# A change to a kernel

A Trainium2 kernel in raw Bass. Each change is traced through the code before it is run; then its result is given, and at the end why.

## The inputs

The reference program's inputs, by name, type and shape:

~~~text
L0_attn_x: float32 [2, 1024, 256]
L0_attn_W_in: float32 [1344, 256]
L0_attn_conv_w: float32 [768, 4]
L0_attn_dt_bias: float32 [64]
L0_attn_A_log: float32 [64]
L0_attn_D: float32 [64]
L0_attn_norm_w: float32 [512]
L0_attn_W_out: float32 [256, 512]
L0_ffn_w_gate: float32 [256, 8]
L0_ffn_w_gate_up: float32 [8, 256, 256]
L0_ffn_w_down: float32 [8, 128, 256]
L0_ffn_w_sh_gate_up: float32 [256, 1024]
L0_ffn_w_sh_down: float32 [512, 256]
L1_attn_w_qkv: float32 [768, 256]
L1_attn_b_qkv: float32 [768]
L1_attn_w_out: float32 [256, 256]
L1_attn_b_out: float32 [256]
L1_ffn_w1: float32 [1024, 256]
L1_ffn_b1: float32 [1024]
L1_ffn_w2: float32 [256, 1024]
L1_ffn_b2: float32 [256]
L2_attn_ln_scale: float32 [256]
L2_attn_ln_bias: float32 [256]
L2_attn_mix_k: float32 [256]
L2_attn_mix_v: float32 [256]
L2_attn_mix_r: float32 [256]
L2_attn_time_first: float32 [256]
L2_attn_time_decay: float32 [256]
L2_attn_Wk: float32 [256, 256]
L2_attn_Wv: float32 [256, 256]
L2_attn_Wr: float32 [256, 256]
L2_attn_Wo: float32 [256, 256]
L2_ffn_wq_gate: int32 [704, 256]
L2_ffn_s_gate: float32 [704]
L2_ffn_wq_up: int32 [704, 256]
L2_ffn_s_up: float32 [704]
L2_ffn_wq_down: int32 [256, 704]
L2_ffn_s_down: float32 [256]
L3_attn_ln1_g: float32 [256]
L3_attn_ln1_b: float32 [256]
L3_attn_ln2_g: float32 [256]
L3_attn_ln2_b: float32 [256]
L3_attn_tm_g: float32 [256]
L3_attn_tm_b: float32 [256]
L3_attn_time_decay: float32 [256]
L3_attn_time_first: float32 [256]
L3_attn_Wk: float32 [256, 256]
L3_attn_Wv: float32 [256, 256]
L3_attn_Wr: float32 [256, 256]
L3_attn_Wo: float32 [256, 256]
L3_attn_bo: float32 [256]
L3_attn_cm_g: float32 [256]
L3_attn_cm_b: float32 [256]
L3_attn_Wck: float32 [256, 1024]
L3_attn_Wcv: float32 [1024, 256]
L3_attn_Wcr: float32 [256, 256]
L3_ffn_router_weight: float32 [8, 256]
L3_ffn_router_bias: float32 [8]
L3_ffn_gate_up_proj: float32 [8, 256, 512]
L3_ffn_gate_up_proj_bias: float32 [8, 512]
L3_ffn_down_proj: float32 [8, 256, 256]
L3_ffn_down_proj_bias: float32 [8, 256]
~~~

## The kernel

This version passes the check below. Parts that the changes do not touch are left out, as marked.

~~~python
from contextlib import ExitStack
import concourse.bass as bass
from concourse import mybir
from concourse.alu_op_type import AluOpType as ALU
F32 = mybir.dt.float32
I32 = mybir.dt.int32
ACT = mybir.ActivationFunctionType
AX = mybir.AxisListType
P = 128
BATCH, SEQ, DIM = 2, 1024, 256
TOKENS = BATCH * SEQ
TILES = TOKENS // P
GROUP = 512
GT = GROUP // P
HALVES = SEQ // GROUP
DK = DIM // P
# ... lines 17 to 21 left out
SHARED = 4
# ... lines 23 to 32 left out
    at, found = 0, {}
# ... lines 34 to 40 left out
class Event:
    def __init__(self, sem, per, credit=0, base=0):
        self.sem, self.per, self.credit, self.base = sem, per, credit, base
    def grant(self, eng):
        eng.sem_inc(self.sem, self.credit)
    def done(self, trip, n=None):
        n = self.per - 1 if n is None else n
        return self.base + self.credit + trip * self.per + n + 1
    def room(self, trip, n=0):
        return self.base + trip * self.per + n + 1
# ... lines 51 to 54 left out
    def wait_room(self, pe, trip, n):
        pe.wait_ge(self.freed.sem, self.freed.room(trip, n))
    def wait_filled(self, eng, trip, n):
        eng.wait_ge(self.filled.sem, self.filled.done(trip, n))
# ... lines 59 to 63 left out
def layer0(nc, mem, ctx, io):
    sb, ps, sem = mem.scoped(ctx, "l0")
    RING = 4
    x, ident, ones = mem.x, mem.ident, mem.ones
    col, row = mem.col, mem.l0_row
    w = mem.l0
    before = sb("before", [P, 1, P])
    after = sb("after", [P, P])
    lower = mem.lower
    exp_a = sb("exp_a", [P, HEADS])
    stats = sb("stats", [P, TILES, 6])
    moments = sb("moments", [P, TILES, 2])
    rstd = sb("rstd", [P, TILES])
    xnT = sb("xnT", [P, DK, GROUP])
# ... lines 78 to 80 left out
    hT = sb("hT", [P, L0_UNITS, GROUP])
# ... lines 82 to 101 left out
    xn = r[:, 0:2, :, :].rearrange("p a h i -> p (a h i)").rearrange("p (t d) -> p t d", t=GT)
    sg = e[:, 0:2, :, :].rearrange("p a h i -> p a (h i)")
# ... lines 104 to 109 left out
    bank = [ps(f"l0_b{i}", [P, GROUP]) for i in range(8)]
# ... lines 111 to 123 left out
    moments_ready = Event(sem("l0_moments_ready"), 1)
    rstd_ready = Event(sem("l0_rstd_ready"), 1)
    xn_ready = Event(sem("l0_xn_ready"), 1)
# ... lines 127 to 132 left out
    silu_ready = Event(sem("l0_silu_ready"), L0_UNITS)
# ... lines 134 to 171 left out
    def _(pe):
        def mm(out, lhsT, rhs, start=True, stop=True, **kw):
            return nc.tensor.matmul(out, lhsT, rhs, start=start, stop=stop, **kw)
        def down(g, n):
# ... lines 176 to 194 left out
        with pe.Fori(0, BATCH) as b:
            with pe.Fori(0, HALVES) as half:
# ... lines 197 to 209 left out
                for t in range(GT):
                    for k in range(DK):
                        xt = xnT[:, k, t * P:(t + 1) * P]
                        mm(bank[7][:, 8 * t:8 * t + 8], xt, w.router[:, k, :], k == 0, k == DK - 1)
                    for k in range(DK):
                        xt = xnT[:, k, t * P:(t + 1) * P]
# ... lines 216 to 250 left out
                def b_and_cb(c):
                    tok = slice(c * P, (c + 1) * P)
# ... lines 253 to 264 left out
                for c in range(NCH):
                    tok = slice(c * P, (c + 1) * P)
# ... lines 267 to 382 left out
    def _(pool):
# ... lines 384 to 393 left out
        with pool.Fori(0, BATCH) as b:
            with pool.Fori(0, HALVES) as half:
                g = b * HALVES + half
                pool.wait_ge(a_ready.sem, a_ready.done(g))
                def out_scale(c):
                    pool.wait_ge(ssq_ready.sem, ssq_ready.done(g, c))
                    nc.gpsimd.tensor_tensor(yr[:, 1:2], yr[:, 0:1], mem.neg_half[:, 0:1], ALU.pow).then_inc(
# ... lines 401 to 415 left out
    def _(dve):
        def down_add(g, n):
# ... lines 418 to 420 left out
            for i, t in enumerate(tiles):
                xt = x[:, g * GT + t, :]
                scale = comb[:, t, u - SHARED:u - SHARED + 1] if u >= SHARED else 1.0
# ... lines 424 to 430 left out
        def out_add(g, c):
            dve.drain()
            dve.wait_ge(yr_ready.sem, yr_ready.done(g, c))
            xt = x[:, g * GT + c, :]
# ... lines 435 to 450 left out
        dve.wait_ge(mem.x_ready, 16 * (TILES // GT))
# ... lines 452 to 457 left out
        nc.vector.tensor_scalar(moments[:, :, 1], moments[:, :, 1], 1e-5, None, ALU.add).then_inc(
            moments_ready.sem, 1)
        dve.wait_ge(rstd_ready.sem, 1)
        with dve.Fori(0, BATCH) as b:
# ... lines 462 to 464 left out
            with dve.Fori(0, HALVES) as half:
# ... lines 466 to 470 left out
                last.then_inc(xn_ready.sem, 1)
# ... lines 472 to 519 left out
                for u in range(L0_UNITS):
# ... lines 521 to 523 left out
                    dve.wait_ge(silu_ready.sem, silu_ready.done(g, u))
                    nc.vector.tensor_tensor(hT[:, u, :], sg[:, u % 2, :], bank[5][:, :], ALU.mult).then_inc(
# ... lines 526 to 551 left out
                def finish_y(c):
                    tok = slice(c * P, (c + 1) * P)
# ... lines 554 to 560 left out
                    nc.vector.tensor_tensor(yg[:, :, :], yg[:, :, :], zs[:, :, tok], ALU.mult).then_inc(
# ... lines 562 to 603 left out
class Jobs:
# ... lines 605 to 619 left out
    def bank(self, job):
        return self.banks[:, self.place[job][0], :]
    def wait_room(self, pe, trip, job):
        b, n = self.place[job]
        pe.wait_ge(self.freed[b].sem, self.freed[b].room(trip, n))
    def fill(self, last, job):
        last.then_inc(self.filled[self.place[job][0]].sem, 1)
    def wait_filled(self, eng, trip, job):
        b, n = self.place[job]
        eng.wait_ge(self.filled[b].sem, self.filled[b].done(trip, n))
    def free(self, last, job):
        last.then_inc(self.freed[self.place[job][0]].sem, 1)
HB_TILES = SEQ // P
FFN_BLK = 8
BIT_EPS = 1e-8
def layer1(nc, mem, ctx, io):
    sb, ps, sem = mem.scoped(ctx, "l1")
    x, ident, ones, col, row, w = mem.x, mem.ident, mem.ones, mem.col, mem.row, mem.l1
    stats = sb("stats", [P, GT, 6])
    moments = sb("moments", [P, GT, 2])
    rstd = sb("rstd", [P, GT])
    xn = sb("xn", [P, GT, DIM])
    xnT = sb("xnT", [P, DK, GROUP])
# ... lines 643 to 645 left out
    hT = sb("hT", [P, FFN_BLK, GROUP])
# ... lines 647 to 658 left out
    at = 0
# ... lines 660 to 677 left out
    jobs = Jobs(mem, banks, BATCH, order)
    moments_ready = Event(sem("l1_moments_ready"), HALVES)
    rstd_ready = Event(sem("l1_rstd_ready"), HALVES)
    xn_ready = Event(sem("l1_xn_ready"), HALVES)
# ... lines 682 to 686 left out
    h_ready = Event(sem("l1_h_ready"), FFN_BLK * HALVES)
# ... lines 688 to 701 left out
    def _(pe):
        def mm(out, lhsT, rhs, start=True, stop=True):
            return nc.tensor.matmul(out, lhsT, rhs, start=start, stop=stop)
# ... lines 705 to 708 left out
        with pe.Fori(0, BATCH) as b:
            for hf in range(HALVES):
                pe.wait_ge(xn_ready.sem, xn_ready.done(b, hf))
# ... lines 712 to 714 left out
                        last = nc.tensor.transpose(jobs.bank(("xnT", hf, k))[:, t * P:(t + 1) * P],
                                                   xn[:, t, k * P:(k + 1) * P], ident[:, :])
# ... lines 717 to 740 left out
                pe.wait_ge(h_ready.sem, h_ready.done(b, (hf + 1) * FFN_BLK - 1))
# ... lines 742 to 790 left out
    def _(act):
        with act.Fori(0, BATCH) as b:
            for hf in range(HALVES):
                half = slice(hf * GROUP, (hf + 1) * GROUP)
                jobs.wait_filled(act, b, ("xnT", hf, 1))
                nc.scalar.activation(xnT[:, 1, :], jobs.bank(("xnT", hf, 1)), ACT.Copy).then_inc(xnT_act.sem, 1)
                jobs.free(act.drain(), ("xnT", hf, 1))
                for name, dst, base in (("k", kT, 2), ("q", qT, 0)):
                    for m in range(DK):
                        jobs.wait_filled(act, b, (name, hf, m))
                        nc.scalar.activation(dst[:, m, half], jobs.bank((name, hf, m)), ACT.Identity,
                                             bias=col("b_qkv", base + m)).then_inc(kq_ready.sem, 1)
                        jobs.free(act.drain(), (name, hf, m))
                for f in range(FFN_BLK):
                    jobs.wait_filled(act, b, ("f", hf, f))
                    nc.scalar.activation(hT[:, f, :], jobs.bank(("f", hf, f)), ACT.Gelu,
                                         bias=col("b1", f)).then_inc(h_ready.sem, 1)
                    jobs.free(act.drain(), ("f", hf, f))
            def turn(qt):
                jobs.wait_filled(act, b, ("t", qt, 1))
                if qt % GT == 0 and qt > 0:
                    jobs.wait_filled(act, b, ("c", qt // GT - 1, 1))
                at = (qt % GT) * P
                nc.scalar.activation(pT[:, GT:, at:at + P],
                                     jobs.bank(("t", qt, 1)).rearrange("p (t q) -> p t q", t=GT),
                                     ACT.Copy).then_inc(pT_act.sem, 1)
                jobs.free(act.drain(), ("t", qt, 1))
            def context(hf):
                for k in range(DK):
                    jobs.wait_filled(act, b, ("c", hf, k))
                    nc.scalar.activation(cT[:, k, :], jobs.bank(("c", hf, k)), ACT.Copy).then_inc(c_ready.sem, 1)
                    jobs.free(act.drain(), ("c", hf, k))
            for qt in range(HB_TILES):
# ... lines 824 to 831 left out
                for i in range(2):
                    jobs.free(act.drain(), ("s", qt, i))
# ... lines 834 to 840 left out
    def _(pool):
# ... lines 842 to 844 left out
        with pool.Fori(0, BATCH) as b:
            for hf in range(HALVES):
                pool.wait_ge(moments_ready.sem, moments_ready.done(b, hf))
                nc.gpsimd.tensor_tensor(rstd[:, :], moments[:, :, 1], mem.neg_half[:, 0:GT], ALU.pow).then_inc(
                    rstd_ready.sem, 1)
                pool.wait_ge(xn_ready.sem, xn_ready.done(b, hf))
                xg = x[:, bass.ds(b * HB_TILES + hf * GT, GT), :]
                nc.gpsimd.tensor_tensor(xg, xg, spread(bias_row[:, :], 1, GT), ALU.add).then_inc(bias_added.sem, 1)
    @block.vector
    def _(dve):
# ... lines 855 to 877 left out
        with dve.Fori(0, BATCH) as b:
            for hf in range(HALVES):
# ... lines 880 to 886 left out
                nc.vector.tensor_scalar(moments[:, :, 1], moments[:, :, 1], 1e-5, None, ALU.add).then_inc(
                    moments_ready.sem, 1)
                dve.wait_ge(rstd_ready.sem, rstd_ready.done(b, hf))
# ... lines 890 to 892 left out
                last.then_inc(xn_ready.sem, 1)
                jobs.wait_filled(dve, b, ("xnT", hf, 0))
                nc.vector.tensor_copy(xnT[:, 0, :], jobs.bank(("xnT", hf, 0))).then_inc(xnT_dve.sem, 1)
                jobs.free(dve.drain(), ("xnT", hf, 0))
                for t in range(GT // 2):
# ... lines 898 to 902 left out
                    jobs.free(dve.drain(), ("v", hf, t))
                dve.wait_ge(bias_added.sem, bias_added.done(b, hf))
                for t in range(GT // 2):
                    jobs.wait_filled(dve, b, ("d", hf, t))
                    xt = x[:, bass.ds(t0 + 2 * t, 2), :]
                    last = nc.vector.tensor_tensor(xt, xt, jobs.bank(("d", hf, t)).rearrange(
                        "p (t d) -> p t d", t=2), ALU.add)
                    jobs.free(last, ("d", hf, t))
            def turn(qt):
                jobs.wait_filled(dve, b, ("t", qt, 0))
                if qt % GT == 0 and qt > 0:
                    jobs.wait_filled(dve, b, ("c", qt // GT - 1, 1))
                at = (qt % GT) * P
                nc.vector.tensor_copy(pT[:, 0:GT, at:at + P],
                                      jobs.bank(("t", qt, 0)).rearrange("p (t q) -> p t q", t=GT)).then_inc(
                    pT_dve.sem, 1)
                jobs.free(dve.drain(), ("t", qt, 0))
            def project(hf):
# ... lines 921 to 923 left out
                for t in range(GT // 2):
                    jobs.wait_filled(dve, b, ("o", hf, t))
                    for i in range(2):
                        xt = x[:, b * HB_TILES + hf * GT + 2 * t + i, :]
                        last = nc.vector.scalar_tensor_tensor(
                            out=xt, in0=jobs.bank(("o", hf, t))[:, i * DIM:(i + 1) * DIM],
                            scalar=rsum[:, 2 * t + i:2 * t + i + 1], in1=xt, op0=ALU.mult, op1=ALU.add)
                    jobs.free(last, ("o", hf, t))
            for qt in range(HB_TILES):
# ... lines 933 to 939 left out
                if qt > 0:
                    turn(qt - 1)
                if qt % GT == 0 and qt > 0:
                    project(qt // GT - 1)
            turn(HB_TILES - 1)
            project(HALVES - 1)
            dve.drain()
QH = 704
Q_BLK = -(-QH // P)
ZERO_POINT = 128.0
P_START = 1.0 - 1e30
def q_rows(u):
    return min(P, QH - u * P)
# ... lines 953 to 961 stand in the diff
    keep = sb("keep", [P, 3, DK])
    part = sb("part", [P, DK, GROUP])
    x2 = part[:, :, :].rearrange("p a n -> p (a n)").rearrange("p (t d) -> p t d", t=GT)
# ... lines 965 to 976 left out
    e2v = xn[:, :, :].rearrange("p t d -> p (t d)").rearrange("p (a n) -> p a n", a=DK)
    rw = c2v
# ... lines 979 to 992 stand in the diff
    skip_added = Event(sem("l2_skip_added"), 1)
    mix_ready = Event(sem("l2_mix_ready"), 3)
# ... lines 995 to 1002 left out
    silu_ready = Event(sem("l2_silu_ready"), Q_BLK)
    h_ready = Event(sem("l2_h_ready"), Q_BLK, credit=2)
# ... lines 1005 to 1012 left out
    def _(pe):
        def mm(out, lhsT, rhs, start=True, stop=True):
            return nc.tensor.matmul(out, lhsT, rhs, start=start, stop=stop)
        def turn(g, name, src):
            for k in range(DK):
                jobs.wait_room(pe, g, (name, k))
                for t in range(GT):
                    last = nc.tensor.transpose(jobs.bank((name, k))[:, t * P:(t + 1) * P],
                                               src[:, t, k * P:(k + 1) * P], ident[:, :])
                jobs.fill(last, (name, k))
        pe.wait_ge(weights_ready, 1)
# ... lines 1024 to 1034 stand in the diff
                        for k in range(DK):
# ... lines 1036 to 1061 stand in the diff
        act.wait_ge(mem.col_ready, 16)
        nc.scalar.activation(wdec[:, :], mem.cols[:, COL_AT["time_decay"]:COL_AT["time_decay"] + DK],
                             ACT.Exp).then_inc(decay_exp, 1)
# ... lines 1065 to 1078 stand in the diff
                        nc.scalar.activation(dst[:, n, :], jobs.bank((name, n)), ACT.Copy).then_inc(kvr_ready.sem, 1)
                        jobs.free(act.drain(), (name, n))
                for n in range(DK):
                    jobs.wait_filled(act, g, ("r", n))
                    nc.scalar.activation(rr[:, n, :], jobs.bank(("r", n)), ACT.Sigmoid).then_inc(kvr_ready.sem, 1)
                    jobs.free(act.drain(), ("r", n))
# ... lines 1085 to 1109 stand in the diff
                    arg_pool.sem, 1)
                pool.wait_ge(q_ready.sem, q_ready.done(g))
                nc.gpsimd.tensor_tensor(e1[:, :, :], pmax[:, :, 0:GROUP], q[:, :, :], ALU.subtract).then_inc(
                    arg_pool.sem, 1)
                pool.wait_ge(exp_ready.sem, exp_ready.done(g, 2))
                nc.gpsimd.tensor_tensor(e2v[:, :, :], e2[:, :, :], vv[:, :, :], ALU.mult).then_inc(e2v_ready.sem, 1)
    @block.vector
# ... lines 1117 to 1122 stand in the diff
        for lo, hi, rows in ((0, Q_BLK - 1, P), (Q_BLK - 1, Q_BLK, q_rows(Q_BLK - 1))):
            d = w.down[0:rows, lo:hi, :]
            nc.vector.tensor_scalar(d, d.bitcast(I32), ZERO_POINT, None, ALU.subtract)
        dve.wait_ge(mem.row_ready, 16)
        dve.drain()
        for lo, hi, rows in ((0, Q_BLK - 1, P), (Q_BLK - 1, Q_BLK, q_rows(Q_BLK - 1))):
            d = w.down[0:rows, lo:hi, :]
            nc.vector.tensor_tensor(d, d, spread(row("s_down"), 1, hi - lo)[0:rows], ALU.mult)
        dve.drain().then_inc(weights_ready, 1)
        mix0 = COL_AT["mix_k"]
        nc.vector.tensor_scalar(keep[:, :, :].rearrange("p a b -> p (a b)"), mem.cols[:, mix0:mix0 + 3 * DK],
                                -1.0, 1.0, ALU.mult, ALU.add)
        dve.wait_ge(decay_exp, 1)
        nc.vector.tensor_scalar(wdec[:, :], wdec[:, :], -1.0, None, ALU.mult)
        dve.drain()
        with dve.Fori(0, BATCH) as b:
            nc.vector.memset(x2T[:, :, 0:1], 0.0)
            nc.vector.memset(pmax[:, :, 0:1], P_START)
            nc.vector.memset(num[:, :, 0:1], 0.0)
            nc.vector.memset(den[:, :, 0:1], 0.0)
# ... lines 1143 to 1167 stand in the diff
                jobs.free(dve.drain(), ("x2T", 0))
                dve.wait_ge(xT_act.sem, xT_act.done(g))
                for i, name in enumerate(("mix_k", "mix_v", "mix_r")):
                    for k in range(DK):
                        nc.vector.tensor_scalar(part[:, k, :], x2T[:, k, 0:GROUP], keep[:, i, k:k + 1], None, ALU.mult)
                    dve.drain()
                    for k in range(DK):
                        last = nc.vector.scalar_tensor_tensor(out=mixed[:, i, k, :], in0=x2T[:, k, 1:],
                                                              scalar=col(name, k), in1=part[:, k, :],
# ... lines 1177 to 1183 stand in the diff
                                                 initial=pmax[:, k, 0:1], op0=ALU.add, op1=ALU.max)
                dve.drain().then_inc(max_ready.sem, 1)
                for k in range(DK):
                    nc.vector.scalar_tensor_tensor(out=c1[:, k, :], in0=pmax[:, k, 0:GROUP], scalar=wdec[:, k:k + 1],
                                                   in1=pmax[:, k, 1:], op0=ALU.add, op1=ALU.subtract)
                dve.drain().then_inc(arg_dve.sem, 1)
                for k in range(DK):
                    nc.vector.scalar_tensor_tensor(out=q[:, k, :], in0=kk[:, k, :], scalar=col("time_first", k),
                                                   in1=pmax[:, k, 0:GROUP], op0=ALU.add, op1=ALU.max)
                dve.drain().then_inc(q_ready.sem, 1)
                for k in range(DK):
                    nc.vector.scalar_tensor_tensor(out=e2[:, k, :], in0=kk[:, k, :], scalar=col("time_first", k),
                                                   in1=q[:, k, :], op0=ALU.add, op1=ALU.subtract)
# ... lines 1197 to 1201 left out
                    nc.vector.tensor_tensor_scan(den[:, k, 1:], c1[:, k, :], c2[:, k, :], initial=den[:, k, 0:1],
                                                 op0=ALU.mult, op1=ALU.add)
                dve.drain()
# ... lines 1205 to 1211 stand in the diff
                nc.vector.tensor_tensor(c2v[:, :, :], e1[:, :, :], num[:, :, 0:GROUP], ALU.mult)
                nc.vector.tensor_tensor(c1[:, :, :], c1[:, :, :], e2[:, :, :], ALU.add)
                dve.drain()
                nc.vector.scalar_tensor_tensor(out=c2[:, :, :], in0=c1[:, :, :], scalar=0.0, in1=c1[:, :, :],
                                               op0=ALU.is_equal, op1=ALU.add)
# ... lines 1217 to 1222 stand in the diff
                dve.drain()
                nc.vector.tensor_tensor(c2v[:, :, :], c2v[:, :, :], c2[:, :, :], ALU.mult)
                for s in (pmax, num, den):
# ... lines 1226 to 1247 stand in the diff
I_BLK = 2
CM_BLK = 8
def layer3(nc, mem, ctx, io):
    sb, ps, sem = mem.scoped(ctx, "l3")
    x, ident, ones, col, row, w = mem.x, mem.ident, mem.ones, mem.col, mem.row, mem.l3
    stats = sb("stats", [P, GT, 6])
    moments = sb("moments", [P, GT, 2])
    rstd = sb("rstd", [P, GT])
    xn = sb("xn", [P, HB_TILES, DIM])
    tmp = sb("tmp", [P, GT, DIM])
    xnT = sb("xnT", [P, DK, SEQ])
# ... lines 1259 to 1267 left out
    hT = sb("hT", [P, 2, I_BLK, GROUP])
    x2 = sb("x2", [P, GT, DIM])
# ... lines 1270 to 1288 left out
    N_UNITS = HALVES * N_EXP
    PLAN = [("norm_x", 0), ("norm_l", 0), ("hidden", 0), ("norm_m", 0), ("activate", 0)]
    extra = {1: [("mix", 0), ("norm_x", 1)], 2: [("norm_l", 1)], 3: [("norm_m", 1)], 4: [("turn_l", 1)],
             5: [("mix", 1)], 6: [("time_row", 0)], 7: [("turn", 0)], 8: [("norm_c", 0)],
             9: [("turn_c", 0), ("bias", 0)], 10: [("kc", 0)], 11: [("vc", 0), ("turn", 1)], 12: [("norm_c", 1)],
# ... lines 1294 to 1325 left out
    jobs = Jobs(mem, banks, BATCH, [(n, i % 8) for i, n in enumerate(names)])
    norm_steps = [(step, n) for step, n in PLAN if step in ("norm_x", "norm_l", "norm_m", "turn", "norm_c")]
    norm_at = {step: i for i, step in enumerate(norm_steps)}
    NORMS = len(norm_steps)
    moments_ready = Event(sem("l3_moments_ready"), NORMS)
    rstd_ready = Event(sem("l3_rstd_ready"), NORMS)
    xn_ready = Event(sem("l3_xn_ready"), HALVES)
# ... lines 1333 to 1345 left out
    h_ready = Event(sem("l3_h_ready"), N_UNITS)
# ... lines 1347 to 1361 left out
    def _(pe):
        def mm(out, lhsT, rhs, start=True, stop=True):
            return nc.tensor.matmul(out, lhsT, rhs, start=start, stop=stop)
        def turn(b, name, hf, src, t0):
            for k in range(DK):
                jobs.wait_room(pe, b, (name, hf, k))
                for t in range(GT):
                    last = nc.tensor.transpose(jobs.bank((name, hf, k))[:, t * P:(t + 1) * P],
                                               src[:, t0 + t, k * P:(k + 1) * P], ident[:, :])
                jobs.fill(last, (name, hf, k))
        def norm_x(b, hf):
            pe.wait_ge(xn_ready.sem, xn_ready.done(b, hf))
# ... lines 1374 to 1398 left out
        def hidden(b, n):
            hf, e = n // N_EXP, n % N_EXP
            for m in range(I_BLK):
                for name, base in (("g", 0), ("u", I_BLK * P)):
                    jobs.wait_room(pe, b, (name, n, m))
                    c0 = base + m * P
                    for k in range(DK):
                        last = mm(jobs.bank((name, n, m)), w.gate_up[:, e * DK + k, c0:c0 + P],
                                  xnT[:, k, hf * GROUP:(hf + 1) * GROUP], k == 0, k == DK - 1)
                    jobs.fill(last, (name, n, m))
        def down(b, n):
            e = n % N_EXP
            pe.wait_ge(h_ready.sem, h_ready.done(b, n))
# ... lines 1412 to 1493 left out
    def _(act):
# ... lines 1495 to 1498 left out
        def norm_x(b, hf):
            half = slice(hf * GROUP, (hf + 1) * GROUP)
            jobs.wait_filled(act, b, ("xnT", hf, 1))
            nc.scalar.activation(xnT[:, 1, half], jobs.bank(("xnT", hf, 1)), ACT.Copy).then_inc(xnT_act.sem, 1)
            jobs.free(act.drain(), ("xnT", hf, 1))
# ... lines 1504 to 1506 left out
        def turn_l(b, hf):
# ... lines 1508 to 1512 left out
            nc.scalar.activation(xlT[:, 1, 1:], jobs.bank(("xl", hf, 1)), ACT.Identity, bias=col("tm_b", 1),
                                 scale=col("tm_g", 1)).then_inc(xlT_act.sem, 1)
            jobs.free(act.drain(), ("xl", hf, 1))
        def mix(b, hf):
            half = slice(hf * GROUP, (hf + 1) * GROUP)
            for n in range(DK):
                jobs.wait_filled(act, b, ("r", hf, n))
                nc.scalar.activation(rT[:, n, half], jobs.bank(("r", hf, n)), ACT.Sigmoid).then_inc(r_ready.sem, 1)
                jobs.free(act.drain(), ("r", hf, n))
        def hidden(b, n):
            for m in range(I_BLK):
                act.wait_ge(g_ready.sem, g_ready.done(b, n * I_BLK + m))
                nc.scalar.activation(s_[:, m, :], g_[:, m, :], ACT.Sigmoid, scale=ALPHA).then_inc(s_ready.sem, 1)
        def turn(b, hf):
            act.wait_ge(u_row_ready.sem, u_row_ready.done(b))
            if hf == 1:
                jobs.wait_filled(act, b, ("to", 0, GT // 2 - 1))
            for k in range(DK):
                last = nc.scalar.activation(toT[:, k, :], rT[:, k, hf * GROUP:(hf + 1) * GROUP], ACT.Copy,
                                            scale=ucol[:, k:k + 1])
            last.then_inc(to_ready.sem, 1)
        def turn_c(b, hf):
            jobs.wait_filled(act, b, ("xc", hf, 1))
            nc.scalar.activation(xcT[:, 1, 1:], jobs.bank(("xc", hf, 1)), ACT.Identity, bias=col("cm_b", 1),
                                 scale=col("cm_g", 1)).then_inc(xcT_act.sem, 1)
            jobs.free(act.drain(), ("xc", hf, 1))
        def channel_in(b, hf):
            for t in range(GT // 2):
# ... lines 1541 to 1543 left out
                jobs.free(act.drain(), ("rc", hf, t))
            for f in range(CM_BLK):
                jobs.wait_filled(act, b, ("kc", hf, f))
                nc.scalar.activation(kcT[:, f, :], jobs.bank(("kc", hf, f)), ACT.Relu).then_inc(relu_ready.sem, 1)
                jobs.free(act.drain(), ("kc", hf, f))
# ... lines 1549 to 1557 left out
    def _(pool):
        nc.gpsimd.iota(xnT[:, 0, :], pattern=[[-1, SEQ]], base=SEQ - 1, channel_multiplier=0,
                       allow_small_or_imprecise_dtypes=True).then_inc(steps_ready, 1)
        def power(b, n):
            pool.wait_ge(moments_ready.sem, moments_ready.done(b, n))
            nc.gpsimd.tensor_tensor(rstd[:, :], moments[:, :, 1], mem.neg_half[:, 0:GT], ALU.pow).then_inc(
                rstd_ready.sem, 1)
        def one_norm(step):
            return lambda b, hf: power(b, norm_at[step, hf])
        def hidden(b, n):
            for m in range(I_BLK):
                i = n * I_BLK + m
                pool.wait_ge(s_ready.sem, s_ready.done(b, i))
                nc.gpsimd.tensor_tensor(gs[:, m, :], g_[:, m, :], s_[:, m, :], ALU.mult).then_inc(gs_ready.sem, 1)
# ... lines 1572 to 1585 left out
    def _(dve):
        def normalise(b, n, src, dst, eps):
# ... lines 1588 to 1593 left out
            nc.vector.tensor_scalar(moments[:, :, 1], moments[:, :, 1], eps, None, ALU.add).then_inc(
                moments_ready.sem, 1)
            dve.wait_ge(rstd_ready.sem, rstd_ready.done(b, n))
# ... lines 1597 to 1606 left out
        def norm_x(b, hf):
            t0, half = hf * GT, slice(hf * GROUP, (hf + 1) * GROUP)
            normalise(b, norm_at["norm_x", hf], lambda t: x[:, b * HB_TILES + t0 + t, :], lambda t: xn[:, t0 + t, :],
                      1e-5).then_inc(xn_ready.sem, 1)
            jobs.wait_filled(dve, b, ("xnT", hf, 0))
            nc.vector.tensor_copy(xnT[:, 0, half], jobs.bank(("xnT", hf, 0))).then_inc(xnT_dve.sem, 1)
            jobs.free(dve.drain(), ("xnT", hf, 0))
# ... lines 1614 to 1622 left out
        def norm_m(b, hf):
# ... lines 1624 to 1629 left out
            nc.vector.tensor_tensor(lg[:, :, :], lg[:, :, :], spread(lmax[:, :], 2, N_EXP), ALU.subtract).then_inc(
# ... lines 1631 to 1638 left out
        def turn_l(b, hf):
# ... lines 1640 to 1643 left out
            jobs.free(dve.drain(), ("xl", hf, 0))
# ... lines 1645 to 1663 left out
        def mix(b, hf):
            half = slice(hf * GROUP, (hf + 1) * GROUP)
            dve.drain()
            for k in range(DK):
# ... lines 1668 to 1671 left out
                jobs.free(dve.drain(), ("v", hf, k))
        def hidden(b, n):
            e = n % N_EXP
            for m in range(I_BLK):
                jobs.wait_filled(dve, b, ("g", n, m))
                nc.vector.tensor_scalar(g_[:, m, :], jobs.bank(("g", n, m)), col("eb_gate", I_BLK * e + m), LIMIT,
                                        ALU.add, ALU.min).then_inc(g_ready.sem, 1)
                jobs.free(dve.drain(), ("g", n, m))
                jobs.wait_filled(dve, b, ("u", n, m))
                nc.vector.tensor_scalar(u_[:, m, :], jobs.bank(("u", n, m)), up_bias[:, I_BLK * e + m:I_BLK * e + m + 1],
                                        LIMIT + 1.0, ALU.add, ALU.min)
                jobs.free(dve.drain(), ("u", n, m))
        def activate(b, n):
# ... lines 1685 to 1688 left out
            last.then_inc(h_ready.sem, 1)
            dve.drain()
        def down(b, n):
            hf, e = n // N_EXP, n % N_EXP
            for t in range(GT // 2):
                jobs.wait_filled(dve, b, ("d", n, t))
                for i in range(2):
                    tile = hf * GT + 2 * t + i
                    xt = x[:, b * HB_TILES + tile, :]
# ... lines 1698 to 1702 left out
        def time_row(b, _):
# ... lines 1704 to 1708 left out
            jobs.free(dve.drain(), "time_row")
        def turn(b, hf):
            for t in range(GT // 2):
                jobs.wait_filled(dve, b, ("to", hf, t))
                t0 = hf * GT + 2 * t
                last = nc.vector.tensor_tensor(x2[:, 2 * t:2 * t + 2, :], xn[:, t0:t0 + 2, :],
                                               jobs.bank(("to", hf, t)).rearrange("p (t d) -> p t d", t=2), ALU.add)
                jobs.free(last, ("to", hf, t))
            dve.drain()
            normalise(b, norm_at["turn", hf], lambda t: x2[:, t, :], lambda t: tmp[:, t, :], L3_EPS)
            affine(tmp[:, :, :], "ln2_g", "ln2_b")
        def norm_c(b, hf):
            xg = x[:, bass.ds(b * HB_TILES + hf * GT, GT), :]
            nc.vector.tensor_tensor(xg, xg, x2[:, :, :], ALU.add)
            normalise(b, norm_at["norm_c", hf], lambda t: tmp[:, t, :], lambda t: tmp[:, t, :], L3_EPS).then_inc(xc_ready.sem, 1)
        def turn_c(b, hf):
# ... lines 1725 to 1727 left out
            jobs.free(dve.drain(), ("xc", hf, 0))
        def channel_out(b, hf):
            xg = x[:, bass.ds(b * HB_TILES + hf * GT, GT), :]
# ... lines 1731 to 1741 left out
        def bias(b, hf):
            jobs.wait_filled(dve, b, ("ct", hf))
            nc.vector.tensor_copy(combT[:, :], jobs.bank(("ct", hf))[0:N_EXP, :]).then_inc(combT_ready.sem, 1)
            jobs.free(dve.drain(), ("ct", hf))
            for t in range(GT // 2):
                jobs.wait_filled(dve, b, ("db", hf, t))
                xt = x[:, bass.ds(b * HB_TILES + hf * GT + 2 * t, 2), :]
# ... lines 1749 to 1775 left out
        self.region, self.at = region, 0
# ... lines 1777 to 1780 left out
class Memory(Named):
# ... lines 1782 to 1785 left out
        def sb(name, shape, dt=F32):
            return ctx.enter_context(nc.sbuf_tensor(f"{prefix}_{name}", shape, dt))
        def ps(name, shape, dt=F32):
            return ctx.enter_context(nc.psum_tensor(name, shape, dt))
        def sem(name):
            return self.ctx.enter_context(nc.semaphore(name))
        return sb, ps, sem
    def after_l0(self):
        sb, _, sem = self.scoped(self.ctx, "mid")
        self.rows = sb("vector_rows", [P, N_ROWS])
# ... lines 1796 to 1799 left out
        w.gate, w.up = [take(DK, QH) for _ in range(2)]
        w.down = take(Q_BLK, DIM)
        w.sem = sem("w_l2")
# ... lines 1803 to 1806 left out
        w.sem, w.loads = sem("w_l3"), 10
        take = Taker(self.region_a)
        w.gate_up = take(N_EXP * DK, 2 * I_BLK * P)
        w.down = take(N_EXP * I_BLK, DIM)
# ... lines 1811 to 1816 left out
    def load_l2(self, sp, io):
# ... lines 1818 to 1822 left out
        down = w.down.bitcast(I32)
# ... lines 1824 to 1838 left out
    def col(self, name, n=0):
        at = COL_AT[name] + n
        return self.cols[:, at:at + 1]
    def l0_row(self, name):
        at = L0_ROW_AT[name]
        return self.l0_rows[:, at:at + dict(L0_ROWS)[name]]
    def row(self, name):
        at = ROW_AT[name]
        return self.rows[:, at:at + dict(ROWS)[name]]
def start_up(nc, mem, ctx, io):
    sb, _, sem = mem.scoped(mem.ctx, "all")
    mem.x = sb("x", [P, TILES, DIM])
    mem.ident = sb("ident", [P, P])
    mem.ones = sb("ones", [P, P])
    mem.neg_half = sb("neg_half", [P, TILES])
    mem.lower = sb("lower", [P, N_EXP, N_EXP])
    mem.cols = sb("cols", [P, N_COLS])
    mem.l0_rows = sb("l0_rows", [P, N_L0_ROWS])
    mem.x_ready, mem.col_ready = sem("x_ready"), sem("col_ready")
    mem.l0_row_ready, mem.row_ready = sem("l0_row_ready"), sem("row_ready")
    mem.const_ready, mem.n_const = sem("const_ready"), 1
    mem.region_a = sb("region_a", [P, 13088])
    mem.region_b = sb("region_b", [P, 6144])
# ... lines 1862 to 1867 left out
    w.down = take(L0_UNITS, DIM)
# ... lines 1869 to 1875 left out
    l1.sem = sem("w_l1")
# ... lines 1877 to 1880 left out
        at = i * 512 + u * P
# ... lines 1882 to 1917 left out
    sem = mem.ctx.enter_context(nc.semaphore("out_written"))
# ... lines 1919 to 1927 left out
        mem = Memory(nc, whole)
# ... lines 1929 to 1938 left out
def lay_out(v):
# ... lines 1940 to 1944 left out
    def rows(*parts):
# ... lines 1946 to 1999 left out
~~~

## The check

Each version is built for the chip and then run in the instruction-level simulator with its race detector on. The run must end, and the outputs must be finite and agree with the reference within bounds. A version can fail by a data race, a semaphore race, a deadlock, NaN or inf, wrong values, a read of memory that it has not written, or a refusal by the build. The simulator fills memory that was never written with NaN and refuses most reads of bytes that still belong to an earlier tile.

## Change 1, to the kernel above

~~~diff
--- before.py
+++ after.py
@@ -953,9 +953,11 @@
 def layer2(nc, mem, ctx, io):
     sb, ps, sem = mem.scoped(ctx, "l2")
     x, ident, ones, col, row, w = mem.x, mem.ident, mem.ones, mem.col, mem.row, mem.l2
-    stats = sb("stats", [P, GT, 6])
-    moments = sb("moments", [P, 2, GT, 2])
-    rstd = sb("rstd", [P, 2, GT])
+    stats = sb("stats", [P, TILES, 6])
+    moments = sb("moments", [P, TILES, 2])
+    rstd = sb("rstd", [P, TILES])
+    moments2 = sb("moments2", [P, GT, 2])
+    rstd2 = sb("rstd2", [P, GT])
     xn = sb("xn", [P, GT, DIM])
     xnT = sb("xnT", [P, DK, GROUP])
     x2T = sb("x2T", [P, DK, 1 + GROUP])
@@ -979,14 +981,18 @@
     sg = sb("sg", [P, 2, GROUP])
     hT = sb("hT", [P, Q_BLK, GROUP])
     banks = ps("l2_banks", [P, 8, GROUP])
-    names = [("xnT", k) for k in range(DK)] + [("x2T", k) for k in range(DK)]
-    names += [(n, k) for n in ("k", "v", "r") for k in range(DK)]
-    for u in range(Q_BLK):
-        names += [("g", u), ("u", u)]
-    names += [("o", t) for t in range(GT // 2)]
+    ORDER = ["xnT", 0, 1, "x2T", 2, "k", "v", "r", 3, 4, 5, "down", "o"]
+    names = []
+    for part_ in ORDER:
+        if isinstance(part_, int):
+            names += [("g", part_), ("u", part_)]
+        else:
+            names += [(part_, k) for k in range(2)]
     jobs = Jobs(mem, banks, BATCH * HALVES, [(n, i % 8) for i, n in enumerate(names)])
-    moments_ready = Event(sem("l2_moments_ready"), 2)
-    rstd_ready = Event(sem("l2_rstd_ready"), 2)
+    moments_ready = Event(sem("l2_moments_ready"), 1)
+    rstd_ready = Event(sem("l2_rstd_ready"), 1)
+    moments2_ready = Event(sem("l2_moments2_ready"), 1)
+    rstd2_ready = Event(sem("l2_rstd2_ready"), 1)
     xn_ready = Event(sem("l2_xn_ready"), 2)
     xT_dve = Event(sem("l2_xT_dve"), 2)
     xT_act = Event(sem("l2_xT_act"), 2)
@@ -1024,11 +1030,15 @@
         with pe.Fori(0, BATCH) as b:
             with pe.Fori(0, HALVES) as half:
                 g = b * HALVES + half
-                pe.wait_ge(xn_ready.sem, xn_ready.done(g, 0))
-                turn(g, "xnT", xn)
-                pe.wait_ge(xn_ready.sem, xn_ready.done(g, 1))
-                turn(g, "x2T", x2)
-                for i, (name, m) in enumerate((("k", w.k), ("v", w.v), ("r", w.r))):
+                def hidden(u):
+                    rows = q_rows(u)
+                    for name, m in (("g", w.gate), ("u", w.up)):
+                        jobs.wait_room(pe, g, (name, u))
+                        for k in range(DK):
+                            last = mm(jobs.bank((name, u))[0:rows, :], m[:, k, u * P:u * P + rows], xnT[:, k, :],
+                                      k == 0, k == DK - 1)
+                        jobs.fill(last, (name, u))
+                def time_mix(i, name, m):
                     pe.wait_ge(mix_ready.sem, mix_ready.done(g, i))
                     for n in range(DK):
                         jobs.wait_room(pe, g, (name, n))
@@ -1036,26 +1046,38 @@
                             last = mm(jobs.bank((name, n)), m[:, k, n * P:(n + 1) * P], mixed[:, i, k, :],
                                       k == 0, k == DK - 1)
                         jobs.fill(last, (name, n))
-                for u in range(Q_BLK):
-                    rows = q_rows(u)
-                    for name, m in (("g", w.gate), ("u", w.up)):
-                        jobs.wait_room(pe, g, (name, u))
-                        for k in range(DK):
-                            last = mm(jobs.bank((name, u))[0:rows, :], m[:, k, u * P:u * P + rows], xnT[:, k, :],
-                                      k == 0, k == DK - 1)
-                        jobs.fill(last, (name, u))
+                pe.wait_ge(xn_ready.sem, xn_ready.done(g, 0))
+                turn(g, "xnT", xn)
+                pe.wait_ge(xT_dve.sem, xT_dve.done(g, 0))
+                pe.wait_ge(xT_act.sem, xT_act.done(g, 0))
+                hidden(0)
+                hidden(1)
+                pe.wait_ge(xn_ready.sem, xn_ready.done(g, 1))
+                turn(g, "x2T", x2)
+                hidden(2)
+                time_mix(0, "k", w.k)
+                time_mix(1, "v", w.v)
+                time_mix(2, "r", w.r)
+                for u in range(3, Q_BLK):
+                    hidden(u)
                 pe.wait_ge(h_ready.sem, h_ready.done(g))
+                for t in range(GT // 2):
+                    jobs.wait_room(pe, g, ("down", t))
+                    for i in range(2):
+                        out = jobs.bank(("down", t))[:, i * DIM:(i + 1) * DIM]
+                        tok = slice((2 * t + i) * P, (2 * t + i + 1) * P)
+                        for u in range(Q_BLK):
+                            rows = q_rows(u)
+                            last = mm(out, hT[0:rows, u, tok], w.down[0:rows, u, :], u == 0, u == Q_BLK - 1)
+                    jobs.fill(last, ("down", t))
                 pe.wait_ge(rw_ready.sem, rw_ready.done(g))
                 for t in range(GT // 2):
                     jobs.wait_room(pe, g, ("o", t))
                     for i in range(2):
                         out = jobs.bank(("o", t))[:, i * DIM:(i + 1) * DIM]
                         tok = slice((2 * t + i) * P, (2 * t + i + 1) * P)
-                        for u in range(Q_BLK):
-                            rows = q_rows(u)
-                            mm(out, hT[0:rows, u, tok], w.down[0:rows, u, :], u == 0, False)
                         for k in range(DK):
-                            last = mm(out, rw[:, k, tok], w.o[:, k, :], False, k == DK - 1)
+                            last = mm(out, rw[:, k, tok], w.o[:, k, :], k == 0, k == DK - 1)
                     jobs.fill(last, ("o", t))
     @block.scalar
     def _(act):
@@ -1065,14 +1087,24 @@
         with act.Fori(0, BATCH) as b:
             with act.Fori(0, HALVES) as half:
                 g = b * HALVES + half
+                def silu(u):
+                    rows = q_rows(u)
+                    jobs.wait_filled(act, g, ("g", u))
+                    act.wait_ge(h_ready.sem, h_ready.room(g, u))
+                    nc.scalar.activation(sg[0:rows, u % 2, :], jobs.bank(("g", u))[0:rows, :], ACT.Silu,
+                                         scale=col("s_gate", u)[0:rows, :]).then_inc(silu_ready.sem, 1)
+                    jobs.free(act.drain(), ("g", u))
                 jobs.wait_filled(act, g, ("xnT", 1))
                 nc.scalar.activation(xnT[:, 1, :], jobs.bank(("xnT", 1)), ACT.Copy).then_inc(xT_act.sem, 1)
                 jobs.free(act.drain(), ("xnT", 1))
+                silu(0)
+                silu(1)
                 jobs.wait_filled(act, g, ("x2T", 1))
                 act.wait_ge(reset_done.sem, reset_done.done(b))
                 nc.scalar.activation(x2T[:, 1, 1:], jobs.bank(("x2T", 1)), ACT.Identity, bias=col("ln_bias", 1),
                                      scale=col("ln_scale", 1)).then_inc(xT_act.sem, 1)
                 jobs.free(act.drain(), ("x2T", 1))
+                silu(2)
                 for name, dst in (("k", kk), ("v", vv)):
                     for n in range(DK):
                         jobs.wait_filled(act, g, (name, n))
@@ -1085,25 +1117,20 @@
                 for buf, event, n in ((c1, arg_dve, 0), (c2, arg_pool, 0), (e2, arg_dve, 1), (e1, arg_pool, 1)):
                     act.wait_ge(event.sem, event.done(g, n))
                     nc.scalar.activation(buf[:, :, :], buf[:, :, :], ACT.Exp).then_inc(exp_ready.sem, 1)
-                for u in range(Q_BLK):
-                    rows = q_rows(u)
-                    jobs.wait_filled(act, g, ("g", u))
-                    act.wait_ge(h_ready.sem, h_ready.room(g, u))
-                    nc.scalar.activation(sg[0:rows, u % 2, :], jobs.bank(("g", u))[0:rows, :], ACT.Silu,
-                                         scale=col("s_gate", u)[0:rows, :]).then_inc(silu_ready.sem, 1)
-                    jobs.free(act.drain(), ("g", u))
+                for u in range(3, Q_BLK):
+                    silu(u)
     @block.gpsimd
     def _(pool):
+        pool.wait_ge(moments_ready.sem, 1)
+        nc.gpsimd.tensor_tensor(rstd[:, :], moments[:, :, 1], mem.neg_half[:, :], ALU.pow).then_inc(rstd_ready.sem, 1)
         with pool.Fori(0, BATCH) as b:
             with pool.Fori(0, HALVES) as half:
                 g = b * HALVES + half
-                for i in range(2):
-                    pool.wait_ge(moments_ready.sem, moments_ready.done(g, i))
-                    nc.gpsimd.tensor_tensor(rstd[:, i, :], moments[:, i, :, 1], mem.neg_half[:, 0:GT],
-                                            ALU.pow).then_inc(rstd_ready.sem, 1)
-                    if i == 1:
-                        xg = x[:, bass.ds(g * GT, GT), :]
-                        nc.gpsimd.tensor_tensor(xg, xg, xn[:, :, :], ALU.add).then_inc(skip_added.sem, 1)
+                pool.wait_ge(moments2_ready.sem, moments2_ready.done(g))
+                nc.gpsimd.tensor_tensor(rstd2[:, :], moments2[:, :, 1], mem.neg_half[:, 0:GT], ALU.pow).then_inc(
+                    rstd2_ready.sem, 1)
+                xg = x[:, bass.ds(g * GT, GT), :]
+                nc.gpsimd.tensor_tensor(xg, xg, xn[:, :, :], ALU.add).then_inc(skip_added.sem, 1)
                 pool.wait_ge(kvr_ready.sem, kvr_ready.done(g, 3))
                 pool.wait_ge(max_ready.sem, max_ready.done(g))
                 nc.gpsimd.tensor_tensor(c2[:, :, :], kk[:, :, :], pmax[:, :, 1:], ALU.subtract).then_inc(
@@ -1117,6 +1144,14 @@
     def _(dve):
         jobs.grant(dve)
         h_ready.grant(dve)
+        for t in range(TILES):
+            nc.vector.bn_stats(stats[:, t, :], x[:, t, :])
+        dve.drain()
+        for t in range(TILES):
+            nc.vector.bn_aggr(moments[:, t, :], stats[:, t, :])
+        dve.drain()
+        nc.vector.tensor_scalar(moments[:, :, 1], moments[:, :, 1], 1e-5, None, ALU.add).then_inc(
+            moments_ready.sem, 1)
         dve.wait_ge(w.sem, 16 * 8)
         for part_ in (w.gate, w.up):
             nc.vector.tensor_scalar(part_, part_.bitcast(I32), ZERO_POINT, None, ALU.subtract)
@@ -1143,25 +1178,46 @@
             dve.drain().then_inc(reset_done.sem, 1)
             with dve.Fori(0, HALVES) as half:
                 g = b * HALVES + half
-                for i in range(2):
-                    for t in range(GT):
-                        nc.vector.bn_stats(stats[:, t, :], x[:, g * GT + t, :] if i == 0 else xn[:, t, :])
+                def hidden(u):
+                    rows = q_rows(u)
+                    jobs.wait_filled(dve, g, ("u", u))
+                    dve.wait_ge(silu_ready.sem, silu_ready.done(g, u))
+                    nc.vector.scalar_tensor_tensor(out=hT[0:rows, u, :], in0=jobs.bank(("u", u))[0:rows, :],
+                                                   scalar=col("s_up", u)[0:rows, :], in1=sg[0:rows, u % 2, :],
+                                                   op0=ALU.mult, op1=ALU.mult).then_inc(h_ready.sem, 1)
+                    jobs.free(dve.drain(), ("u", u))
+                def add(name):
+                    for t in range(GT // 2):
+                        jobs.wait_filled(dve, g, (name, t))
+                        xt = x[:, bass.ds(g * GT + 2 * t, 2), :]
+                        last = nc.vector.tensor_tensor(xt, xt, jobs.bank((name, t)).rearrange(
+                            "p (t d) -> p t d", t=2), ALU.add)
+                        jobs.free(last, (name, t))
                     dve.drain()
-                    for t in range(GT):
-                        nc.vector.bn_aggr(moments[:, i, t, :], stats[:, t, :])
-                    dve.drain()
-                    nc.vector.tensor_scalar(moments[:, i, :, 1], moments[:, i, :, 1], 1e-5, None,
-                                            ALU.add).then_inc(moments_ready.sem, 1)
-                    dve.wait_ge(rstd_ready.sem, rstd_ready.done(g, i))
-                    for t in range(GT):
-                        src, dst = (x[:, g * GT + t, :], xn) if i == 0 else (xn[:, t, :], x2)
-                        last = nc.vector.tensor_scalar(dst[:, t, :], src, moments[:, i, t, 0:1],
-                                                       rstd[:, i, t:t + 1], ALU.subtract, ALU.mult)
-                    last.then_inc(xn_ready.sem, 1)
-                    dve.drain()
+                for t in range(GT):
+                    at = g * GT + t
+                    last = nc.vector.tensor_scalar(xn[:, t, :], x[:, at, :], moments[:, at, 0:1],
+                                                   rstd[:, bass.ds(at, 1)], ALU.subtract, ALU.mult)
+                last.then_inc(xn_ready.sem, 1)
+                dve.drain()
+                for t in range(GT):
+                    nc.vector.bn_stats(stats[:, t, :], xn[:, t, :])
+                dve.drain()
+                for t in range(GT):
+                    nc.vector.bn_aggr(moments2[:, t, :], stats[:, t, :])
+                dve.drain()
+                nc.vector.tensor_scalar(moments2[:, :, 1], moments2[:, :, 1], 1e-5, None, ALU.add).then_inc(
+                    moments2_ready.sem, 1)
                 jobs.wait_filled(dve, g, ("xnT", 0))
                 nc.vector.tensor_copy(xnT[:, 0, :], jobs.bank(("xnT", 0))).then_inc(xT_dve.sem, 1)
                 jobs.free(dve.drain(), ("xnT", 0))
+                dve.wait_ge(rstd2_ready.sem, rstd2_ready.done(g))
+                for t in range(GT):
+                    last = nc.vector.tensor_scalar(x2[:, t, :], xn[:, t, :], moments2[:, t, 0:1], rstd2[:, t:t + 1],
+                                                   ALU.subtract, ALU.mult)
+                last.then_inc(xn_ready.sem, 1)
+                dve.drain()
+                hidden(0)
                 jobs.wait_filled(dve, g, ("x2T", 0))
                 nc.vector.tensor_scalar(x2T[:, 0, 1:], jobs.bank(("x2T", 0)), col("ln_scale", 0), col("ln_bias", 0),
                                         ALU.mult, ALU.add).then_inc(xT_dve.sem, 1)
@@ -1177,7 +1233,10 @@
                                                               op0=ALU.mult, op1=ALU.add)
                     last.then_inc(mix_ready.sem, 1)
                     dve.drain()
+                    if i == 0:
+                        hidden(1)
                 nc.vector.tensor_copy(x2T[:, :, 0:1], x2T[:, :, GROUP:])
+                hidden(2)
                 dve.wait_ge(kvr_ready.sem, kvr_ready.done(g, 1))
                 for k in range(DK):
                     nc.vector.tensor_tensor_scan(pmax[:, k, 1:], wdec[:, k:k + 1].broadcast_to([P, GROUP]), kk[:, k, :],
@@ -1205,7 +1264,8 @@
                 for k in range(DK):
                     nc.vector.tensor_tensor_scan(num[:, k, 1:], c1[:, k, :], c2v[:, k, :], initial=num[:, k, 0:1],
                                                  op0=ALU.mult, op1=ALU.add)
-                dve.drain()
+                hidden(3)
+                hidden(4)
                 dve.wait_ge(exp_ready.sem, exp_ready.done(g, 3))
                 nc.vector.tensor_tensor(c1[:, :, :], e1[:, :, :], den[:, :, 0:GROUP], ALU.mult)
                 dve.drain()
@@ -1217,6 +1277,7 @@
                 dve.wait_ge(e2v_ready.sem, e2v_ready.done(g))
                 nc.vector.tensor_tensor(c2v[:, :, :], c2v[:, :, :], e2v[:, :, :], ALU.add)
                 dve.drain()
+                hidden(5)
                 nc.vector.reciprocal(c2[:, :, :], c2[:, :, :])
                 nc.vector.scalar_tensor_tensor(out=c2v[:, :, :], in0=c1[:, :, :], scalar=0.0, in1=c2v[:, :, :],
                                                op0=ALU.not_equal, op1=ALU.mult)
@@ -1226,22 +1287,9 @@
                     nc.vector.tensor_copy(s[:, :, 0:1], s[:, :, GROUP:])
                 dve.drain()
                 nc.vector.tensor_tensor(rw[:, :, :], c2v[:, :, :], rr[:, :, :], ALU.mult).then_inc(rw_ready.sem, 1)
-                for u in range(Q_BLK):
-                    rows = q_rows(u)
-                    jobs.wait_filled(dve, g, ("u", u))
-                    dve.wait_ge(silu_ready.sem, silu_ready.done(g, u))
-                    nc.vector.scalar_tensor_tensor(out=hT[0:rows, u, :], in0=jobs.bank(("u", u))[0:rows, :],
-                                                   scalar=col("s_up", u)[0:rows, :], in1=sg[0:rows, u % 2, :],
-                                                   op0=ALU.mult, op1=ALU.mult).then_inc(h_ready.sem, 1)
-                    jobs.free(dve.drain(), ("u", u))
                 dve.wait_ge(skip_added.sem, skip_added.done(g))
-                for t in range(GT // 2):
-                    jobs.wait_filled(dve, g, ("o", t))
-                    xt = x[:, bass.ds(g * GT + 2 * t, 2), :]
-                    last = nc.vector.tensor_tensor(xt, xt, jobs.bank(("o", t)).rearrange("p (t d) -> p t d", t=2),
-                                                   ALU.add)
-                    jobs.free(last, ("o", t))
-                dve.drain()
+                add("down")
+                add("o")
 L3_EPS = 1e-12
 LIMIT = 7.0
 ALPHA = 1.702
~~~

### Trace

1. The diff, hunk by hunk.
- Buffers: `stats`, `moments` and `rstd` grow to TILES = 16 tiles; `moments2` and `rstd2` are new, with GT = 4 tiles.
- Jobs and events: `ORDER` replaces `names`, with jobs "down" added. `moments_ready` and `rstd_ready` become one-shot (per = 1); `moments2_ready` and `rstd2_ready` are new.
- PE: `hidden` moves to between and after the transposes, with waits on `xT_dve` and `xT_act`; "down" and "o" become separate accumulations.
- ACT: `silu(u)` is split up as 0, 1, then 2, then 3 to 5.
- Pool: one `pow` over 16 columns before the loop, then a per-trip `pow` into `rstd2` and the skip add.
- DVE prologue: statistics of all 16 tiles of `x`.
- DVE loop: normalisation rewritten; `hidden(u)` scattered; `add("down")` and `add("o")`; one drain after the `num` scan replaced by `hidden(3)` and `hidden(4)`.

2. Space. The growth is (96-24) + (32-16) + (16-8) + 8 + 4 = 108 floats, or 432 bytes per partition. That is small.

3. Bank placement. Q_BLK = ceil(704/128) = 6, and `q_rows(5)` = 64. The 26 jobs land as follows: xnT 0,1; g0,u0,g1,u1 in 2 to 5; x2T 6,7; g2,u2 in 0,1; k 2,3; v 4,5; r 6,7; g3 to u5 in 0 to 5; down 6,7; o 0,1. PE issues in exactly this order: `turn` xnT, hidden 0 and 1, x2T, hidden 2, k, v, r, hidden 3 to 5, down, o. The use number within each bank therefore rises with issue order.

4. Can PE, ACT and DVE block each other? u2 needs bank 1, which ACT frees after its xnT copy. k1 needs bank 3, freed by DVE `hidden(0)`, which precedes the mix steps. v1 needs bank 5 (u1), freed by `hidden(1)` after `mix_ready` step 0; PE needs only steps 0 and 1 by then. u3 needs bank 1 (u2), freed by `hidden(2)`, ahead of the DVE wait on `kvr_ready`. down needs r, freed by ACT after its sigmoids. o needs g3 and u3, freed by silu 3 and hidden 3.

ACT takes x2T only after `silu(1)`, which waits for g1; PE fills g1 before the x2T transposes. `silu(2)` waits for `h_ready.room(0,2)` = 3, which is the credit 2 plus hidden 0. `silu(3)` needs 4 and `silu(5)` needs 6, which is hidden 3. DVE reaches hidden 3 after the scans, which need exps 0 and 1. ACT runs all four exps before `silu(3)`, and their arguments come from DVE and pool steps ahead of it. No cycle appears. On trip 1, `room(1,1)` = 8 is met by hidden 5 of trip 0.

5. Reuse of `sg` and `hT`. `silu(u)` writes slot u % 2 only after hidden u-2 has incremented `h_ready`, so slot 1 for u = 3 follows hidden 1. `hT` of the next trip is written after DVE has waited for "down" to fill, and PE reads it only under `h_ready.done(g)`. Both are ordered.

6. Are both halves of `xnT` present when PE `hidden(0)` reads them? `pe.wait_ge(xT_dve.sem, xT_dve.done(g, 0))` and its `xT_act` twin cover the two writers. Yes.

7. `x2` is a view of `part`. DVE writes `part` in the mix step after `wait_filled` for ("x2T", 0) and after `xT_act.done(g)`, and ACT made that last increment after ("x2T", 1) was filled. The PE reads of `x2` are over by then. `e2v` is a view of `xn`: pool writes it after its own skip add and after exp 2, long after DVE and PE read `xn`. Ordered.

8. Does the lost drain after the `num` scan matter? `hidden(3)` touches `hT`, bank 1 and `sg`, none of them scan operands, and ends in `dve.drain()`. `hidden(4)` drains again. `c1` is overwritten after that, so the removal closes here.

9. Accumulation. "down" starts with `u == 0` and stops at `u == Q_BLK - 1`; "o" starts at `k == 0`. Group i = 0 ends before i = 1 starts in the same bank. Per the Trainium skill's page on PSUM, `first_mm` clears the bits and not the data, so the first half's finished sums stay.

10. The new statistics path. DVE: `bn_stats`, drain, `bn_aggr`, drain, then `tensor_scalar(moments[:, :, 1], ...)` with `.then_inc(moments_ready.sem, 1)`. Pool: `pool.wait_ge(moments_ready.sem, 1)`, then `pow` into `rstd[:, :]` with `.then_inc(rstd_ready.sem, 1)`. The pool side is ordered after DVE.

Who waits on `rstd_ready`? The removed block carried `dve.wait_ge(rstd_ready.sem, rstd_ready.done(g, i))`. The new loop opens with `nc.vector.tensor_scalar(xn[:, t, :], x[:, at, :], moments[:, at, 0:1], rstd[:, bass.ds(at, 1)], ...)` with no wait before it. On trip 0, at = 0 to 3 reads columns 0 to 3 that pool writes.

11. Could another wait order it? From the `moments_ready` increment to that read, DVE waits on `w.sem` (DMA), `mem.row_ready` (DMA) and `decay_exp`. The last is incremented by ACT, which before it waits only on `mem.col_ready` in the printed lines. None is raised by pool or follows from the `pow`. The drains concern DVE's own work. DVE's first wait on a pool event in the loop is `rstd2_ready.done(g)`, after the read of `rstd`. Every line of this stretch is printed, the memsets and `reset_done` included, and `reset_done` is DVE's own increment. Layer 0, by contrast, has `dve.wait_ge(rstd_ready.sem, 1)` at this point. The overview page of the Trainium skill says that engines run independently and synchronise only through semaphores. Nothing orders the pool write of `rstd` with the DVE read on trip 0.

12. Consequence. In time the weight load probably gives the `pow` ample room, so values may well come out right; if the read came early it would find bytes that the `pow` had not yet written. With the `pow` first, the race detector sees a write and a read of the same bytes on two engines with no semaphore path. For trips 1 to 3, the wait on `rstd2_ready` in trip 0 follows pool's earlier `pow`, so only the first trip is exposed.

13. The skip add on `x`. DVE's reads of `x` for `xn` are drained before `moments2_ready`, on which pool waits, and DVE's adds follow `skip_added`. Closed.

14. Weighing. Banks, credits, views and accumulation close. The missing wait on `rstd_ready` is present on every schedule as an unordered pair, ahead of anything else in the loop. The forecast is a data race on `rstd` between the pool `pow` and the first DVE normalisation; unwritten data is the less likely form, given the long waits between.

Verdict before the run: it fails with a data race (chance of passing: 4 in 100).

### Result

The version failed with a data race.

~~~text
RaceCondition: Single-core race (core 0)
READ(l2_rstd) without proper synchronization with prior op WRITE(l2_rstd) which is Pool instruction #299, but this READ is only synchronized with Pool instructions through #298.
Prior Instruction I-4685 :  PL TensorTensor wait:S[l2_moments_ready]>=1 out=[dt.float32@l2_rstd_set:[[16, 128], [1, 16]]] in=[dt.float32@l2_moments_set+1:[[32, 128], [2, 16]], dt.float32@all_neg_half_set:[[16, 128], [1, 16]]] op=AluOpType.pow  update:S[l2_rstd_ready]++1
Current Instruction I-4805 : DVE TensorScalarPtr out=[dt.float32@l2_xn_set:[[1024, 128], [1, 256]]] in=[dt.float32@all_x_set:R[DVE_tmp_4816][[4096, 128], [1, 256]], dt.float32@l2_moments_set:R[DVE_tmp_4822][[32, 128], [1, 1]], dt.float32@l2_rstd_set:R[DVE_tmp_4826][[16, 128], [1, 1]]] op0=AluOpType.subtract reverse0=False op1=AluOpType.mult reverse1=False apply_transpose=False is_tensor_scalar_addr=False is_scalar_tensor_tensor=False is_tensor_tensor_scan=False negate_second_output=False 
~~~

## Trying a fix

Step 10 found this fault. The unsynchronised WRITE is Pool instruction #299, the `pow` into `l2_rstd`; the READ, I-4805, is the first DVE normalisation. `rstd_ready` is raised but never awaited. One wait before the loop covers all sixteen columns; `moments2` and `rstd2` keep theirs.

~~~diff
--- before.py
+++ after.py
@@ -1169,4 +1169,5 @@
                                 -1.0, 1.0, ALU.mult, ALU.add)
         dve.wait_ge(decay_exp, 1)
+        dve.wait_ge(rstd_ready.sem, 1)
         nc.vector.tensor_scalar(wdec[:, :], wdec[:, :], -1.0, None, ALU.mult)
         dve.drain()
~~~

The `pow` raises `rstd_ready` to 1 once, and DVE now waits for that before its loop, so every read of `rstd` follows the write. No deadlock can arise: `pow` needs only `moments_ready`, which DVE raises earlier in its prologue. No space or other count changes. The remaining risk is a second fault in the reordered loop that this race hid; the banks, credits and views recounted show none. Chance of passing: 91 in 100.

The patched version passed the check.

The pass confirms that the missing wait was the reported fault and that the wait closes it without a deadlock; the patched version was not run on a chip. The patch cures the fault and keeps the whole change. It sits before the `wdec` multiply and the first memsets, slightly ahead of the first read of `rstd`, so it gives up only their possible overlap with the `pow`. The printed code shows no other read of `rstd` in this layer. The try's recount of banks, credits and views reaches into lines left out above, among them lines 605 to 619 of `Jobs` and lines 965 to 976, and for those it rests on the run that passed; every line from the increment of `moments_ready` to the first read of `rstd` is printed.

## Why change 1 failed

The deciding rule is in the Trainium skill's overview page: engines run independently and are ordered only through semaphores. Before the change, `dve.wait_ge(rstd_ready.sem, rstd_ready.done(g, i))` protected the DVE read.

A chip has the same unordered pair. How often the read would come too early there is not known, since no version was run on a chip.

The trace in hindsight. The forecast was right, and by the true cause. Steps 10 and 11 decided it, and both hold: the removed block took the only wait on `rstd_ready` with it, and no remaining DVE wait stands in. The numbers hold on recount: 108 floats or 432 bytes, 26 jobs, `room(0,2)` = 3, `room(1,1)` = 8. The patched version differs from the failing one by the single wait, so its pass shows no fault in bank order, credits, views of `part` and `xn`, the dropped drain or the split accumulation, for the simulator only. Step 12's remark that the load probably leaves the `pow` room is a guess about timing.

To carry over. When the write of a value that another engine reads is moved, for instance out of a loop, look for a semaphore path from the new write to each read: a wait on its own completion event, or on another event that is ordered after the write. The old wait may leave with the deleted block, and the event may then be incremented without any waiter.
